# A change to a kernel

A Trainium2 kernel in Tile for eight cores. Each change is traced through the code before it is run; then its result is given, and at the end why.

## The inputs

From the reference program:

~~~python
kernel_name = 'mk_adaln_d2_jaxref_r8_11a483'
~~~

The reference program's inputs, by name, type and shape, before any split over the cores:

~~~text
L0_attn_inputs: bfloat16 [8, 1024, 128]
L0_attn_Wq: bfloat16 [128, 32]
L0_attn_Wk: bfloat16 [128, 32]
L0_attn_Wvdown: bfloat16 [128, 32]
L0_attn_Wvup: bfloat16 [32, 128]
L0_ffn_Wg: bfloat16 [128, 128]
L0_ffn_bg: bfloat16 [128]
L0_ffn_We: bfloat16 [8, 128, 128]
L0_ffn_be: bfloat16 [8, 128]
L0_c: bfloat16 [8, 128]
L0_wmod: bfloat16 [128, 768]
L1_attn_Wq: bfloat16 [128, 128]
L1_attn_Wk: bfloat16 [128, 128]
L1_attn_Wv: bfloat16 [128, 128]
L1_attn_Wout: bfloat16 [128, 128]
L1_attn_bout: bfloat16 [128]
L1_ffn_W1: bfloat16 [8, 512, 128]
L1_ffn_b1: bfloat16 [8, 512]
L1_ffn_W2: bfloat16 [8, 128, 512]
L1_ffn_b2: bfloat16 [8, 128]
L1_c: bfloat16 [8, 128]
L1_wmod: bfloat16 [128, 768]
~~~

## The kernel

This version passes the check below.

~~~python
import heapq
import numpy as np
import concourse.bass as bass
import concourse.tile as tile
from concourse import mybir
F32 = mybir.dt.float32
BF = mybir.dt.bfloat16
F16 = mybir.dt.float16
U32 = mybir.dt.uint32
ALU = mybir.AluOpType
ACTF = mybir.ActivationFunctionType
AX = mybir.AxisListType
ALL8 = ("core_a", "core_b", "hbm")
NEG = -1e30
EPS = 1e-5
def input_shard_spec():
    return {
        "L0_attn_inputs": (ALL8, None, None),
        "L0_c": (ALL8, None),
        "L1_c": (ALL8, None),
        "L1_ffn_W1": (ALL8, None, None),
        "L1_ffn_b1": (ALL8, None),
        "L1_ffn_W2": (ALL8, None, None),
        "L1_ffn_b2": (ALL8, None),
    }
def _constants():
    ident = np.eye(128, dtype=np.float32)
    cmask = np.where(np.arange(128)[None, :] > np.arange(128)[:, None], NEG, 0.0).astype(np.float32)
    iota8 = np.tile(np.arange(8, dtype=np.float32), (128, 1))
    hm = (np.arange(128)[:, None] // 8 == np.arange(16)[None, :]).astype(np.float32)
    return np.concatenate([ident, cmask, iota8, hm], 1).astype(np.float32)
def kernel(tc, ins, outs):
    nc = tc.nc
    out = outs[0]
    V, S, P, T = nc.vector, nc.scalar, nc.gpsimd, nc.tensor
    consts_np = _constants()
    NC = consts_np.shape[1]
    ctab = nc.inline_tensor(consts_np)
    with (
        tc.sbuf_pool(name="w", bufs=1) as w,
        tc.sbuf_pool(name="big", bufs=1) as big,
        tc.sbuf_pool(name="wk", bufs=4) as wk,
        tc.sbuf_pool(name="pp", bufs=4) as pp,
        tc.psum_pool(name="ps", bufs=1) as ps,
    ):
        mode = {"start": True, "n": 0}
        def mt(dt=F32):
            cols = 512 if dt == F32 else 1024
            if mode["start"]:
                mode["n"] += 1
                if mode["n"] % 7 not in (3, 6):
                    return ps.tile([128, cols], dt, name="mx", tag="mx", bufs=5, offset=4096)
            return ps.tile([128, cols], dt, name="m", tag="m", bufs=2, offset=0)
        S.preload_act_table_set("natural_log_exp_and_others")
        wz = w.tile([128, 512], BF, name="wz")
        V.memset(wz[:], 0.0)
        fz = ps.tile([128, 512], F32, name="fz", tag="fz", bufs=1, offset=14336)
        def warm(n):
            for _ in range(n):
                T.matmul(fz[:], lhsT=wz[:, 0:128], rhs=wz[:], start=True, stop=True)
        regions = [tc.manual_schedule(engines={mybir.EngineType.PE})]
        regions[0].__enter__()
        warm(11)
        x = big.tile([128, 8, 128], BF, name="x")
        cst = w.tile([128, NC], F32, name="cst")
        csil = w.tile([128, 2], BF, name="csil")
        wm = [w.tile([128, 768], BF, name=f"wm{i}") for i in range(2)]
        xin = ins["L0_attn_inputs"][0].rearrange("(c p) d -> p c d", p=128)
        nc.sync.dma_start(out=x[:, 0:4, :], in_=xin[:, 0:4, :])
        nc.scalar.dma_start(out=wm[0][:], in_=ins["L0_wmod"][:])
        nc.sync.dma_start(out=csil[:, 0:1], in_=ins["L0_c"][:].rearrange("a p -> p a"))
        nc.scalar.dma_start(out=cst[:], in_=ctab[:])
        nc.sync.dma_start(out=x[:, 4:8, :], in_=xin[:, 4:8, :])
        nc.sync.dma_start(out=csil[:, 1:2], in_=ins["L1_c"][:].rearrange("a p -> p a"))
        wq0 = w.tile([128, 96], BF, name="wq0")
        nc.gpsimd.dma_start(out=wq0[:, 0:32], in_=ins["L0_attn_Wq"][:])
        nc.gpsimd.dma_start(out=wq0[:, 32:64], in_=ins["L0_attn_Wk"][:])
        nc.gpsimd.dma_start(out=wq0[:, 64:96], in_=ins["L0_attn_Wvdown"][:])
        wvup = w.tile([32, 128], BF, name="wvup")
        nc.gpsimd.dma_start(out=wvup[:], in_=ins["L0_attn_Wvup"][:])
        wgb = w.tile([128, 128], BF, name="wgb")
        nc.sync.dma_start(out=wgb[:], in_=ins["L0_ffn_Wg"][:])
        we = w.tile([128, 8, 128], BF, name="we")
        nc.sync.dma_start(out=we[:], in_=ins["L0_ffn_We"][:].rearrange("e d f -> d e f"))
        bgp = w.tile([128, 128], BF, name="bgp")
        bep = w.tile([128, 128], BF, name="bep")
        P.memset(bgp[:], 0.0)
        P.memset(bep[:], 0.0)
        nc.gpsimd.dma_start(out=bgp[0:1, :], in_=ins["L0_ffn_bg"][:].rearrange("(a b) -> a b", a=1))
        nc.gpsimd.dma_start(out=bep[0:8, :], in_=ins["L0_ffn_be"][:])
        wl1 = w.tile([128, 4, 128], BF, name="wl1")
        for n, k in enumerate(("Wq", "Wk", "Wv", "Wout")):
            nc.sync.dma_start(out=wl1[:, n, :], in_=ins["L1_attn_" + k][:])
        nc.sync.dma_start(out=wm[1][:], in_=ins["L1_wmod"][:])
        bout = w.tile([128, 128], BF, name="bout")
        nc.sync.dma_start(out=bout[:], in_=ins["L1_attn_bout"][:].rearrange("(a b) -> a b", a=1).to_broadcast([128, 128]))
        b2b = w.tile([128, 128], BF, name="b2b")
        nc.sync.dma_start(out=b2b[:], in_=ins["L1_ffn_b2"][:].to_broadcast([128, 128]))
        w1 = w.tile([128, 4, 128], BF, name="w1")
        nc.sync.dma_start(out=w1[:], in_=ins["L1_ffn_W1"][0].rearrange("(n p) h -> p n h", p=128))
        w2 = w.tile([128, 512], BF, name="w2")
        nc.sync.dma_start(out=w2[:], in_=ins["L1_ffn_W2"][0])
        b1 = w.tile([128, 4], BF, name="b1")
        nc.sync.dma_start(out=b1[:], in_=ins["L1_ffn_b1"][:].rearrange("a (n p) -> p (a n)", p=128))
        identf = cst[:, 0:128]
        cmf = cst[:, 128:256]
        iota8 = cst[:, 256:264]
        hmf = cst[:, 264:280]
        identb = w.tile([128, 128], BF, name="identb")
        V.tensor_copy(identb[:], identf)
        identh = w.tile([128, 128], F16, name="identh")
        S.copy(identh[:], identf)
        cmb = w.tile([128, 128], BF, name="cmb")
        S.copy(cmb[:], cmf)
        onesb = w.tile([128, 128], BF, name="onesb")
        V.memset(onesb[:], 1.0)
        e0 = w.tile([128, 128], BF, name="e0")
        V.memset(e0[:], 0.0)
        V.memset(e0[0:1, :], 1.0)
        epst = w.tile([128, 1], F32, name="epst")
        V.memset(epst[:], EPS)
        mhalf = w.tile([128, 1], F32, name="mhalf")
        V.memset(mhalf[:], -0.5)
        m8p = w.tile([128, 4, 128], BF, name="m8p")
        def ln_stats(src, n, tag, act):
            mv = wk.tile([128, n, 2], F32, name="mv" + tag)
            for c in range(n):
                st = wk.tile([128, 6], F32, name="st" + tag)
                V.bn_stats(st[:], src(c))
                V.bn_aggr(mv[:, c, :], st[:])
            rs = wk.tile([128, n], F32, name="rs" + tag)
            if act:
                S.activation(rs[:], mv[:, :, 1], ACTF.Ln, bias=epst[:])
                S.activation(rs[:], rs[:], ACTF.Exp, scale=-0.5)
            else:
                P.tensor_scalar(rs[:], mv[:, :, 1], EPS, 1.0, op0=ALU.add, op1=ALU.mult)
                P.tensor_tensor(rs[:], rs[:], mhalf[:, 0:1].to_broadcast([128, n]), op=ALU.pow)
            return mv, rs
        sil = w.tile([128, 2], F32, name="sil")
        sils = w.tile([128, 2, 2], BF, name="sils")
        colm, gate = [], []
        def silu(l):
            sl = slice(l, l + 1)
            S.activation(sil[:, sl], csil[:, sl], ACTF.Exp, scale=-1.0)
            V.tensor_scalar(sil[:, sl], sil[:, sl], 1.0, None, op0=ALU.add)
            V.reciprocal(sil[:, sl], sil[:, sl])
            V.tensor_tensor(sil[:, sl], sil[:, sl], csil[:, sl], op=ALU.mult)
            V.tensor_copy(sils[:, l, 0:1], sil[:, sl])
            V.tensor_tensor(sils[:, l, 1:2], sil[:, sl], sils[:, l, 0:1], op=ALU.subtract)
        def modulation(l):
            pm = mt()
            for n, k in enumerate((0, 1, 3, 4)):
                for j in range(2):
                    T.matmul(pm[:, n:n + 1], lhsT=wm[l][:, 128 * k:128 * k + 128], rhs=sils[:, l, j:j + 1], start=j == 0, stop=j == 1)
            cm = w.tile([128, 4], F32, name=f"colm{l}")
            V.tensor_copy(cm[:, 0:4:2], pm[:, 0:4:2])
            V.tensor_scalar(cm[:, 1:4:2], pm[:, 1:4:2], 1.0, None, op0=ALU.add)
            colm.append(cm)
            silb = w.tile([128, 2, 128], BF, name=f"silb{l}")
            V.tensor_copy(silb[:], sils[:, l, :].rearrange("p (a b) -> p a b", b=1).to_broadcast([128, 2, 128]))
            pg = mt()
            for n, k in enumerate((2, 5)):
                for j in range(2):
                    T.matmul(pg[:, 128 * n:128 * n + 128], lhsT=silb[:, j, :], rhs=wm[l][:, 128 * k:128 * k + 128], start=j == 0, stop=j == 1)
            g = w.tile([128, 256], F32, name=f"gate{l}")
            sg = wk.tile([128, 256], F32, name="sg")
            if l == 0:
                V.tensor_scalar(sg[:], pg[:, 0:256], 0.0, 2.0, op0=ALU.is_ge, op1=ALU.mult)
                V.tensor_scalar(sg[:], sg[:], -1.0, None, op0=ALU.add)
                V.tensor_tensor(g[:], pg[:, 0:256], sg[:], op=ALU.mult)
                V.scalar_tensor_tensor(g[:], g[:], 0.25, sg[:], op0=ALU.max, op1=ALU.mult)
            else:
                gs = wk.tile([128, 256], F32, name="gs", bufs=1)
                S.copy(gs[:], pg[:, 0:256])
                P.tensor_scalar(sg[:], gs[:], 0.0, 2.0, op0=ALU.is_ge, op1=ALU.mult)
                P.tensor_scalar(sg[:], sg[:], -1.0, 1.0, op0=ALU.add, op1=ALU.mult)
                P.tensor_tensor(g[:], gs[:], sg[:], op=ALU.mult)
                P.tensor_scalar(g[:], g[:], 0.25, 1.0, op0=ALU.max, op1=ALU.mult)
                P.tensor_tensor(g[:], g[:], sg[:], op=ALU.mult)
            gate.append(g)
        silu(0)
        modulation(0)
        wq3 = w.tile([128, 96], BF, name="wq3")
        wk3 = w.tile([128, 96], BF, name="wk3")
        P.tensor_copy(wq3[:].rearrange("p (r d) -> p r d", r=3), wq0[:, 0:32].rearrange("p (r d) -> p r d", r=1).to_broadcast([128, 3, 32]))
        P.tensor_copy(wk3[:].rearrange("p (r d) -> p r d", r=3), wq0[:, 32:64].rearrange("p (r d) -> p r d", r=1).to_broadcast([128, 3, 32]))
        pw0 = mt(BF)
        T.transpose(pw0[0:32, 0:128], wq0[:, 64:96], identb[:])
        wvdT = w.tile([32, 128], BF, name="wvdT")
        V.tensor_copy(wvdT[:], pw0[0:32, 0:128])
        pwc = mt()
        T.matmul(pwc[:, 0:128], lhsT=wvdT[:], rhs=wvup[:], start=True, stop=True)
        wc = w.tile([128, 128], F32, name="wc")
        V.tensor_tensor(wc[:], pwc[:, 0:128], gate[0][:, 0:128], op=ALU.mult)
        hT = big.tile([128, 1024], F32, name="hT")
        Qst = big.tile([96, 1024], BF, name="Qst")
        Kst = big.tile([96, 1024], BF, name="Kst")
        Vh = big.tile([128, 8, 128], BF, name="Vh")
        Vl = big.tile([128, 8, 128], BF, name="Vl")
        hh = big.tile([128, 1024], BF, name="hh")
        hl = big.tile([128, 1024], BF, name="hl")
        def norm_t(half):
            sl = slice(512 * half, 512 * half + 512)
            mv, rs = ln_stats(lambda c: x[:, 4 * half + c, :], 4, "a", True)
            pt = mt()
            if half:
                nmr = wk.tile([128, 4], F32, name="nmr")
                V.scalar_tensor_tensor(nmr[:], mv[:, :, 0], -1.0, rs[:], op0=ALU.mult, op1=ALU.mult)
            for cc in range(4):
                c = half * 4 + cc
                xn = wk.tile([128, 128], F32, name="xn")
                if half == 0:
                    V.tensor_scalar(xn[:], x[:, c, :], mv[:, cc, 0:1], rs[:, cc:cc + 1], op0=ALU.subtract, op1=ALU.mult)
                else:
                    S.activation(xn[:], x[:, c, :], ACTF.Identity, scale=rs[:, cc:cc + 1], bias=nmr[:, cc:cc + 1])
                T.transpose(pt[:, 128 * cc:128 * cc + 128], xn[:], identf)
            S.activation(hh[:, sl], pt[:], ACTF.Identity, scale=colm[0][:, 1:2], bias=colm[0][:, 0:1])
            V.tensor_scalar(hT[:, sl], pt[:], colm[0][:, 1:2], colm[0][:, 0:1], op0=ALU.mult, op1=ALU.add)
            (P if half else V).tensor_tensor(hl[:, sl], hT[:, sl], hh[:, sl], op=ALU.subtract)
        Qf = big.tile([32, 512], F32, name="Qf")
        Kf = big.tile([96, 512], F32, name="Kf")
        def proj_qk(half):
            sl = slice(512 * half, 512 * half + 512)
            nq = 96 if half else 32
            pk = mt()
            pq = mt()
            T.matmul(pk[0:96, :], lhsT=wk3[:], rhs=hh[:, sl], start=True, stop=False)
            T.matmul(pq[0:nq, :], lhsT=wq3[:, 0:nq], rhs=hh[:, sl], start=True, stop=False)
            T.matmul(pk[0:96, :], lhsT=wk3[:], rhs=hl[:, sl], start=False, stop=True)
            T.matmul(pq[0:nq, :], lhsT=wq3[:, 0:nq], rhs=hl[:, sl], start=False, stop=True)
            if half:
                S.copy(Kst[:, sl], pk[0:96, :])
                V.tensor_tensor(Kst[64:96, sl], pk[64:96, :], Kst[64:96, sl], op=ALU.subtract)
                S.copy(Qst[:, sl], pq[0:96, :])
                V.tensor_tensor(Qst[32:64, sl], pq[32:64, :], Qst[32:64, sl], op=ALU.subtract)
            else:
                S.copy(Kf[:], pk[0:96, :])
                V.tensor_copy(Qf[:], pq[0:32, :])
        def split_k():
            P.tensor_copy(Kst[:, 0:512], Kf[:])
            P.tensor_tensor(Kst[64:96, 0:512], Kf[64:96, :], Kst[64:96, 0:512], op=ALU.subtract)
        def proj_v(half):
            pv = mt()
            for cc in range(4):
                T.matmul(pv[:, 128 * cc:128 * cc + 128], lhsT=hT[:, 512 * half + 128 * cc:512 * half + 128 * cc + 128], rhs=wc[:], start=True, stop=True)
            vhs = Vh[:, 4 * half:4 * half + 4, :].rearrange("p a b -> p (a b)")
            S.copy(vhs, pv[:])
            V.tensor_tensor(Vl[:, 4 * half:4 * half + 4, :].rearrange("p a b -> p (a b)"), pv[:], vhs, op=ALU.subtract)
        vrb = w.tile([128, 7, 128], F32, name="vrb")
        def v_sums():
            pr = mt()
            for b in range(1, 8):
                T.matmul(pr[:, 0:128], lhsT=onesb[:], rhs=Vh[:, b, :], start=b == 1, stop=b == 7)
            V.tensor_copy(vrb[:, 0, :], pr[:, 0:128])
            cs = w.tile([128, 7, 128], F32, name="cs")
            for a, b in ((1, 4), (4, 7)):
                pr = mt()
                T.matmul(pr[:, 0:128 * (b - a)], lhsT=onesb[:], rhs=Vh[:, a:b, :].rearrange("p a b -> p (a b)"), start=True, stop=True)
                S.copy(cs[:, a:b, :].rearrange("p a b -> p (a b)"), pr[:, 0:128 * (b - a)])
            for i in range(1, 7):
                P.tensor_tensor(vrb[:, i, :], vrb[:, i - 1, :], cs[:, i, :], op=ALU.subtract)
        wgf = w.tile([128, 128], F32, name="wgf")
        P.tensor_copy(wgf[:], wgb[:])
        hm = w.tile([128, 16, 128], BF, name="hm")
        wT = w.tile([128, 4, 128], BF, name="wT")
        boutg = w.tile([128, 128], F32, name="boutg")
        def l1_weights():
            silu(1)
            modulation(1)
            P.tensor_copy(hm[:], hmf.rearrange("p (a b) -> p a b", b=1).to_broadcast([128, 16, 128]))
            pw = mt(BF)
            for n in range(4):
                T.transpose(pw[:, 128 * n:128 * n + 128], wl1[:, n, :], identb[:])
            V.tensor_copy(wT[:, 0:3, :], pw[:, 0:384].rearrange("p (a b) -> p a b", a=3))
            V.tensor_tensor(wT[:, 3, :], pw[:, 384:512], gate[1][:, 0:128], op=ALU.mult)
            P.tensor_tensor(boutg[:], bout[:], gate[1][:, 0:128], op=ALU.mult)
        def ffn_weights(fw):
            pw2 = mt(BF)
            for n in range(4):
                T.transpose(pw2[:, 128 * n:128 * n + 128], w2[:, 128 * n:128 * n + 128], identb[:])
            w2T = w.tile([128, 512], BF, name="w2T")
            V.tensor_copy(w2T[:], pw2[:, 0:512])
            pf = mt()
            for n in range(4):
                T.matmul(pf[:, 0:128], lhsT=w1[:, n, :], rhs=w2T[:, 128 * n:128 * n + 128], start=n == 0, stop=n == 3)
            wf = w.tile([128, 128], BF, name="wf")
            V.tensor_tensor(wf[:], pf[:, 0:128], gate[1][:, 128:256], op=ALU.mult)
            b1b = w.tile([128, 4, 128], BF, name="b1b")
            P.tensor_copy(b1b[:], b1[:].rearrange("p (a b) -> p a b", b=1).to_broadcast([128, 4, 128]))
            pb = mt()
            for n in range(4):
                T.matmul(pb[:, 0:128], lhsT=b1b[:, n, :], rhs=w2T[:, 128 * n:128 * n + 128], start=n == 0, stop=n == 3)
            bff = w.tile([128, 128], F32, name="bff")
            V.tensor_tensor(bff[:], pb[:, 0:128], b2b[:], op=ALU.add)
            P.tensor_tensor(bff[:], bff[:], gate[1][:, 128:256], op=ALU.mult)
            fw[0], fw[1] = wf, bff
        SC = float(32 ** -0.5)
        x2 = big.tile([128, 8, 128], F32, name="x2")
        x2b = big.tile([128, 8, 128], F32, name="x2b")
        QT = big.tile([128, 16, 1024], BF, name="QT")
        KT = big.tile([128, 1024], BF, name="KT")
        V1 = big.tile([128, 8, 16, 9], BF, name="V1")
        def l0_chunk(i, early):
            def evac(o_, i_):
                if early:
                    S.copy(o_, i_)
                else:
                    V.tensor_copy(o_, i_)
            def evac_mod(o_, i_, sc, bi):
                if early:
                    S.activation(o_, i_, ACTF.Identity, scale=sc, bias=bi)
                else:
                    V.tensor_scalar(o_, i_, sc, bi, op0=ALU.mult, op1=ALU.add)
            qs = slice(128 * i, 128 * i + 128)
            W = 128 * (i + 1)
            S2 = wk.tile([128, 1024], F32, name="S2", bufs=3)
            m = wk.tile([128, 2], F32, name="mx")
            npc = (W + 511) // 512
            for pc in range(npc):
                w0, w1_ = 512 * pc, min(W, 512 * pc + 512)
                n = w1_ - w0
                pS = mt()
                last = pc == npc - 1
                if i < 4:
                    T.matmul(pS[:, 0:n], lhsT=Qf[:, qs], rhs=Kf[0:32, 0:n], start=True, stop=False)
                else:
                    T.matmul(pS[:, 0:n], lhsT=Qst[:, qs], rhs=Kst[:, w0:w1_], start=True, stop=not last)
                if last:
                    T.matmul(pS[:, n - 128:n], lhsT=identb[:], rhs=cmb[:], start=False, stop=True)
                tz = wk.tile([128, 512], BF, name="tz")
                V.tensor_scalar(tz[:, 0:n], pS[:, 0:n], 0.0, NEG, op0=ALU.is_equal, op1=ALU.mult)
                V.tensor_tensor_reduce(S2[:, w0:w1_], in0=pS[:, 0:n], in1=tz[:, 0:n], scale=1.0,
                                       scalar=(-3e38 if pc == 0 else m[:, 0:1]), op0=ALU.add, op1=ALU.max,
                                       accum_out=m[:, pc:pc + 1])
            mx = m[:, npc - 1:npc]
            nm = wk.tile([128, 1], F32, name="nm")
            V.tensor_scalar(nm[:], mx, -SC, 0.0, op0=ALU.mult, op1=ALU.add)
            yield
            l = wk.tile([128, 1], F32, name="l")
            Pr = wk.tile([128, 1024], F16, name="Pr", bufs=3)
            S.activation(Pr[:, 0:W], S2[:, 0:W], ACTF.Exp, scale=SC, bias=nm[:], accum_out=l[:])
            f = wk.tile([128, 1], F32, name="f")
            P.tensor_scalar(f[:], mx, -1e29, 1.0, op0=ALU.is_lt, op1=ALU.mult)
            if i < 7:
                l2 = wk.tile([128, 1], F32, name="l2")
                P.tensor_scalar(l2[:], f[:], float(1024 - W), l[:], op0=ALU.mult, op1=ALU.add)
                l = l2
            yield
            pt = mt(F16)
            for b in range(i + 1):
                T.transpose(pt[:, 128 * b:128 * b + 128], Pr[:, 128 * b:128 * b + 128], identh[:])
            PT = wk.tile([128, 1024], F16, name="PT", bufs=3)
            evac(PT[:, 0:W], pt[:, 0:W])
            yield
            pa = mt()
            for b in range(i + 1):
                T.matmul(pa[:, 0:128], lhsT=PT[:, 128 * b:128 * b + 128], rhs=Vh[:, b, :], start=b == 0, stop=False)
                T.matmul(pa[:, 0:128], lhsT=PT[:, 128 * b:128 * b + 128], rhs=Vl[:, b, :], start=False, stop=b == i)
            rl = wk.tile([128, 1], F32, name="rl")
            V.reciprocal(rl[:], l[:])
            x1 = wk.tile([128, 128], F32, name="x1")
            if i < 7:
                A = wk.tile([128, 128], F32, name="A")
                V.scalar_tensor_tensor(A[:], vrb[:, i, :], f[:], pa[:, 0:128], op0=ALU.mult, op1=ALU.add)
                V.scalar_tensor_tensor(x1[:], A[:], rl[:], x[:, i, :], op0=ALU.mult, op1=ALU.add)
            else:
                V.scalar_tensor_tensor(x1[:], pa[:, 0:128], rl[:], x[:, i, :], op0=ALU.mult, op1=ALU.add)
            mv, rs = ln_stats(lambda c: x1[:], 1, "b", early)
            xn = wk.tile([128, 128], F32, name="xn2")
            V.tensor_scalar(xn[:], x1[:], mv[:, 0, 0:1], rs[:], op0=ALU.subtract, op1=ALU.mult)
            yield
            pt = mt()
            T.transpose(pt[:, 0:128], xn[:], identf)
            h2 = wk.tile([128, 128], F32, name="h2")
            evac_mod(h2[:], pt[:, 0:128], colm[0][:, 3:4], colm[0][:, 2:3])
            h2b = wk.tile([128, 128], BF, name="h2b")
            P.tensor_copy(h2b[:], h2[:])
            yield
            pl = mt()
            T.matmul(pl[:, 0:128], lhsT=h2[:], rhs=wgf[:], start=True, stop=False)
            T.matmul(pl[:, 0:128], lhsT=e0[:], rhs=bgp[:], start=False, stop=True)
            mx8 = wk.tile([128, 8], F32, name="mx8")
            V.max(mx8[:], pl[:, 0:128])
            ix8 = wk.tile([128, 8], U32, name="ix8")
            V.max_index(ix8[:], mx8[:], pl[:, 0:128])
            ng = wk.tile([128, 1], F32, name="ng")
            V.tensor_scalar(ng[:], mx8[:, 0:1], -1.0, 0.0, op0=ALU.mult, op1=ALU.add)
            yield
            je = wk.tile([128, 128], F32, name="je")
            pz = wk.tile([128, 1], F32, name="pz")
            S.activation(je[:], pl[:, 0:128], ACTF.Exp, bias=ng[:], accum_out=pz[:])
            pr_ = wk.tile([128, 1], F32, name="pr_")
            V.reciprocal(pr_[:], pz[:])
            V.tensor_single_scalar(ix8[:, 0:1], ix8[:, 0:1], 7, op=ALU.bitwise_and)
            ixf = wk.tile([128, 1], F32, name="ixf")
            V.tensor_copy(ixf[:], ix8[:, 0:1])
            m8 = wk.tile([128, 8], F32, name="m8")
            V.tensor_scalar(m8[:], iota8, ixf[:], pr_[:], op0=ALU.is_equal, op1=ALU.mult)
            mp = m8p[:, i % 4, :]
            P.tensor_copy(mp[:, 0:8], m8[:])
            yield
            pmt = mt(BF)
            T.transpose(pmt[:, 0:128], mp, identb[:])
            m8T = wk.tile([128, 128], BF, name="m8T")
            evac(m8T[:], pmt[:, 0:128])
            gm = wk.tile([128, 8, 128], BF, name="gm")
            for hf in range(2):
                pg = mt()
                T.matmul(pg[:], lhsT=h2b[:], rhs=we[:, 4 * hf:4 * hf + 4, :].rearrange("p a b -> p (a b)"), start=True, stop=True)
                if early and hf:
                    for e in range(4, 8):
                        S.activation(gm[:, e, :], pg[:, 128 * e - 512:128 * e - 384], ACTF.Copy, scale=m8[:, e:e + 1])
                    continue
                V.tensor_tensor(gm[:, 4 * hf:4 * hf + 4, :], pg[:].rearrange("p (a b) -> p a b", a=4),
                                m8[:, 4 * hf:4 * hf + 4].rearrange("p (a b) -> p a b", b=1).to_broadcast([128, 4, 128]),
                                op=ALU.mult)
            yield
            py = mt()
            for e in range(8):
                T.matmul(py[:, 0:128], lhsT=identb[:], rhs=gm[:, e, :], start=e == 0, stop=False)
            T.matmul(py[:, 0:128], lhsT=m8T[:], rhs=bep[:], start=False, stop=True)
            yg = wk.tile([128, 128], F32, name="yg")
            V.scalar_tensor_tensor(yg[:], py[:, 0:128], 0.0, gate[0][:, 128:256], op0=ALU.max, op1=ALU.mult)
            V.tensor_tensor(x2[:, i, :], yg[:], x1[:], op=ALU.add)
            P.tensor_tensor(x2b[:, i, :], x2[:, i, :], boutg[:], op=ALU.add)
            mv, rs = ln_stats(lambda c: x2[:, i, :], 1, "c", early)
            xb = wk.tile([128, 128], BF, name="xb")
            V.tensor_scalar(xb[:], x2[:, i, :], mv[:, 0, 0:1], rs[:], op0=ALU.subtract, op1=ALU.mult)
            yield
            ptb = mt(BF)
            T.transpose(ptb[:, 0:128], xb[:], identb[:])
            hb = wk.tile([128, 128], BF, name="hb")
            evac_mod(hb[:], ptb[:, 0:128], colm[1][:, 1:2], colm[1][:, 0:1])
            yield
            pqk = mt()
            T.matmul(pqk[:, 0:128], lhsT=wT[:, 0, :], rhs=hb[:], start=True, stop=True)
            T.matmul(pqk[:, 128:256], lhsT=wT[:, 1, :], rhs=hb[:], start=True, stop=True)
            T.matmul(pqk[:, 256:384], lhsT=hb[:], rhs=wT[:, 2, :], start=True, stop=True)
            qb = wk.tile([128, 128], BF, name="qb")
            evac(qb[:], pqk[:, 0:128])
            evac(KT[:, qs], pqk[:, 128:256])
            evac(V1[:, i, :, 0:8], pqk[:, 256:384].rearrange("p (h d) -> p h d", h=16))
            for eng, h0 in ((V, 0), (P, 10)):
                h1 = 10 if h0 == 0 else 16
                eng.tensor_tensor(QT[:, h0:h1, qs], qb[:].rearrange("p (a b) -> p a b", a=1).to_broadcast([128, h1 - h0, 128]), hm[:, h0:h1, :], op=ALU.mult)
        SC1 = float(8 ** -0.5)
        mine = big.tile([128, 8, 128], BF, name="mine")
        def exps(pS):
            Pt = pp.tile([128, 1024], BF, name="Pt")
            S.activation(Pt[:], pS[:], ACTF.Exp, scale=SC1)
            return Pt
        def tail(i, acc, co, last):
            a3 = acc[:, co:co + 144].rearrange("p (h d) -> p h d", h=16)
            r16 = wk.tile([128, 16], F32, name="r16")
            V.reciprocal(r16[:], a3[:, :, 8])
            an = wk.tile([128, 16, 8], BF, name="an")
            V.tensor_tensor(an[:], a3[:, :, 0:8], r16[:].rearrange("p (a b) -> p a b", b=1).to_broadcast([128, 16, 8]), op=ALU.mult)
            yield
            pt = mt(BF)
            T.transpose(pt[:, 0:128], an[:].rearrange("p a b -> p (a b)"), identb[:])
            aT = wk.tile([128, 128], BF, name="aT")
            V.tensor_copy(aT[:], pt[:, 0:128])
            yield
            py = mt()
            T.matmul(py[:, 0:128], lhsT=aT[:], rhs=wT[:, 3, :], start=True, stop=True)
            x3 = wk.tile([128, 128], F32, name="x3")
            V.tensor_tensor(x3[:], py[:, 0:128], x2b[:, i, :], op=ALU.add)
            mv, rs = ln_stats(lambda c: x3[:], 1, "d", last)
            x3b = wk.tile([128, 128], F32, name="x3b")
            P.tensor_tensor(x3b[:], x3[:], fw[1][:], op=ALU.add)
            xb = wk.tile([128, 128], BF, name="xb2")
            V.tensor_scalar(xb[:], x3[:], mv[:, 0, 0:1], rs[:], op0=ALU.subtract, op1=ALU.mult)
            yield
            ptb = mt(BF)
            T.transpose(ptb[:, 0:128], xb[:], identb[:])
            hb = wk.tile([128, 128], BF, name="hb2")
            V.tensor_scalar(hb[:], ptb[:, 0:128], colm[1][:, 3:4], colm[1][:, 2:3], op0=ALU.mult, op1=ALU.add)
            yield
            pz_ = mt()
            T.matmul(pz_[:, 0:128], lhsT=hb[:], rhs=fw[0][:], start=True, stop=True)
            V.tensor_tensor(mine[:, i, :], pz_[:, 0:128], x3b[:], op=ALU.add)
            if i in (2, 5):
                gather(i - 2, i + 1)
            elif i > 5:
                gather(i, i + 1)
        def gather(c0, c1):
            n = c1 - c0
            ev = big.tile([128, 8, n * 128], BF, name=f"every{c0}")
            mh = mine[:, c0:c1, :].rearrange("p a b -> p (a b)")
            with tc.collective(replica_groups=[list(range(8))], shared_outs=[ev[:]], sems=1) as cc:
                (recv,) = cc.sems
                inc = cc.remote_dma_broadcast_einops(ev[:], mh, remote_sem=recv, repeat="R p f -> S p R f")
                cc.wait_inc(recv, inc, acquire=[ev[:]])
            for c in range(n):
                nc.sync.dma_start(out=out[:, 128 * (c0 + c):128 * (c0 + c) + 128, :].rearrange("r p d -> p r d"),
                                  in_=ev[:, :, 128 * c:128 * c + 128])
        accs = {}
        pend = []
        done = {}
        def pv(t):
            qc, kc, h0, Pt = t
            acc, co, first = accs[qc]
            for jj in range(8):
                h = h0 + jj
                st = accs["fresh"].pop(id(acc), False)
                T.matmul(acc[:, co + 9 * h:co + 9 * h + 9], lhsT=Pt[:, 128 * jj:128 * jj + 128], rhs=V1[:, kc, h, :],
                         start=st, stop=done[qc] == 15 and jj == 7, skip_group_check=True)
            done[qc] += 1
            if done[qc] == 16:
                finish_chunk(qc)
        accs["fresh"] = {}
        def finish_chunk(qc):
            g = tail(qc, accs[qc][0], accs[qc][1], qc == 7)
            for dt in TAIL:
                at(clock["t"] + dt, lambda: next(g, None))
        def open_acc(qcs):
            acc = ps.tile([128, 512], F32, name="acc", tag="acc", bufs=2, offset=12288)
            accs["fresh"][id(acc)] = True
            for n, qc in enumerate(qcs):
                accs[qc] = (acc, 144 * n, n == 0)
                done[qc] = 0
        def unit(u):
            qc, kc, h0 = u
            pS = ps.tile([128, 1024], F32, name="pS", tag="S", bufs=2, offset=4096)
            for jj in range(2):
                T.matmul(pS[:, 512 * jj:512 * jj + 512], lhsT=KT[:, 128 * kc:128 * kc + 128],
                         rhs=QT[:, h0 + 4 * jj:h0 + 4 * jj + 4, 128 * qc:128 * qc + 128], start=True, stop=True)
            Pt = exps(pS)
            pend.append((qc, kc, h0, Pt))
            if len(pend) > 2:
                pv(pend.pop(0))
        heap = []
        clock = {"t": 0.0, "seq": 0}
        TAIL = (0.0, 1.2, 2.4, 5.0, 6.2)
        EARLY = (0.0, 1.2, 1.8, 2.5, 5.7, 6.4, 7.3, 8.0, 9.8, 12.0, 12.6)
        LATE = (0.0, 3.8, 5.6, 7.0, 10.6, 11.8, 14.0, 15.8, 18.0, 21.0, 22.2)
        T0 = 24.5
        START = (9.8, 11.3, 14.0, 20.0, 32.0, 46.0, 59.0, 71.0)
        UNIT = 0.95
        def at(t, fn):
            clock["seq"] += 1
            heapq.heappush(heap, (t, clock["seq"], fn))
        def run():
            while heap:
                t, _, fn = heapq.heappop(heap)
                clock["t"] = t
                fn()
        pairs = []
        for t in range(6):
            pairs += [(q, t) for q in range(t)] + [(t, k) for k in range(t + 1)]
        pairs += [(q, k) for q in range(6) for k in (6, 7)]
        pairs += [(q, k) for q in (6, 7) for k in range(8)]
        units = [(q, k, h0) for q, k in pairs for h0 in (0, 8)]
        def issue(u):
            if u[0] not in accs:
                open_acc({0: (0, 1, 2), 3: (3, 4, 5)}.get(u[0], (u[0],)))
            unit(u)
            if u == units[-1]:
                while pend:
                    pv(pend.pop(0))
        fw = {}
        norm_t(0)
        warm(4)
        at(7.2, lambda: proj_qk(0))
        at(8.3, lambda: norm_t(1))
        at(8.6, lambda: proj_v(0))
        at(10.8, lambda: proj_v(1))
        at(10.9, lambda: P.memset(m8p[:], 0.0))
        at(12.0, v_sums)
        at(13.0, l1_weights)
        at(14.0, lambda: P.memset(V1[:], 1.0))
        at(14.1, split_k)
        at(19.0, lambda: proj_qk(1))
        for n in range(17):
            at(7.5 + n, lambda: warm(2))
        for i in range(8):
            g = l0_chunk(i, i < 3)
            for dt in (EARLY if i < 3 else LATE):
                at(START[i] + dt, lambda g=g: next(g, None))
        def steady():
            mode["start"] = False
            regions.append(tc.manual_schedule(engines={mybir.EngineType.Activation}))
            regions[1].__enter__()
        at(T0 - 0.01, steady)
        at(T0 + 10.0, lambda: ffn_weights(fw))
        ready = [START[i] + (EARLY if i < 3 else LATE)[-1] + 0.05 for i in range(8)]
        tu = T0
        for u in units:
            tu = max(tu + UNIT, ready[u[0]], ready[u[1]])
            at(tu, lambda u=u: issue(u))
        run()
        for m in reversed(regions):
            m.__exit__(None, None, None)
~~~

## The check

Each version is built for the chip and then run in the instruction-level simulator with its race detector on. The run must end, and the outputs must be finite and agree with the reference within bounds. A version can fail by a data race, a semaphore race, a deadlock, NaN or inf, wrong values, a read of memory that it has not written, or a refusal by the build. The simulator fills memory that was never written with NaN and refuses most reads of bytes that still belong to an earlier tile. Tile gives a tile its slot at its first write; tiles of one tag take their slots in the order in which the code first writes them, while other ready work may be reordered; a deadlock over slots is found when the kernel is built.

## Change 1, to the kernel above

~~~diff
--- before.py
+++ after.py
@@ -60,6 +60,8 @@
                 T.matmul(fz[:], lhsT=wz[:, 0:128], rhs=wz[:], start=True, stop=True)
         regions = [tc.manual_schedule(engines={mybir.EngineType.PE})]
         regions[0].__enter__()
+        front = tc.manual_schedule(engines={mybir.EngineType.DVE, mybir.EngineType.Activation})
+        front.__enter__()
         warm(11)
         x = big.tile([128, 8, 128], BF, name="x")
         cst = w.tile([128, NC], F32, name="cst")
@@ -107,11 +109,8 @@
         iota8 = cst[:, 256:264]
         hmf = cst[:, 264:280]
         identb = w.tile([128, 128], BF, name="identb")
-        V.tensor_copy(identb[:], identf)
         identh = w.tile([128, 128], F16, name="identh")
-        S.copy(identh[:], identf)
         cmb = w.tile([128, 128], BF, name="cmb")
-        S.copy(cmb[:], cmf)
         onesb = w.tile([128, 128], BF, name="onesb")
         V.memset(onesb[:], 1.0)
         e0 = w.tile([128, 128], BF, name="e0")
@@ -156,6 +155,7 @@
             V.tensor_copy(cm[:, 0:4:2], pm[:, 0:4:2])
             V.tensor_scalar(cm[:, 1:4:2], pm[:, 1:4:2], 1.0, None, op0=ALU.add)
             colm.append(cm)
+        def modulation_gate(l):
             silb = w.tile([128, 2, 128], BF, name=f"silb{l}")
             V.tensor_copy(silb[:], sils[:, l, :].rearrange("p (a b) -> p a b", b=1).to_broadcast([128, 2, 128]))
             pg = mt()
@@ -178,20 +178,22 @@
                 P.tensor_scalar(g[:], g[:], 0.25, 1.0, op0=ALU.max, op1=ALU.mult)
                 P.tensor_tensor(g[:], g[:], sg[:], op=ALU.mult)
             gate.append(g)
+        stats = [None, None]
+        stats[0] = ln_stats(lambda c: x[:, c, :], 4, "a", True)
         silu(0)
-        modulation(0)
         wq3 = w.tile([128, 96], BF, name="wq3")
         wk3 = w.tile([128, 96], BF, name="wk3")
         P.tensor_copy(wq3[:].rearrange("p (r d) -> p r d", r=3), wq0[:, 0:32].rearrange("p (r d) -> p r d", r=1).to_broadcast([128, 3, 32]))
         P.tensor_copy(wk3[:].rearrange("p (r d) -> p r d", r=3), wq0[:, 32:64].rearrange("p (r d) -> p r d", r=1).to_broadcast([128, 3, 32]))
-        pw0 = mt(BF)
-        T.transpose(pw0[0:32, 0:128], wq0[:, 64:96], identb[:])
-        wvdT = w.tile([32, 128], BF, name="wvdT")
-        V.tensor_copy(wvdT[:], pw0[0:32, 0:128])
-        pwc = mt()
-        T.matmul(pwc[:, 0:128], lhsT=wvdT[:], rhs=wvup[:], start=True, stop=True)
         wc = w.tile([128, 128], F32, name="wc")
-        V.tensor_tensor(wc[:], pwc[:, 0:128], gate[0][:, 0:128], op=ALU.mult)
+        def v_weights():
+            pw0 = mt(BF)
+            T.transpose(pw0[0:32, 0:128], wq0[:, 64:96], identb[:])
+            wvdT = w.tile([32, 128], BF, name="wvdT")
+            V.tensor_copy(wvdT[:], pw0[0:32, 0:128])
+            pwc = mt()
+            T.matmul(pwc[:, 0:128], lhsT=wvdT[:], rhs=wvup[:], start=True, stop=True)
+            V.tensor_tensor(wc[:], pwc[:, 0:128], gate[0][:, 0:128], op=ALU.mult)
         hT = big.tile([128, 1024], F32, name="hT")
         Qst = big.tile([96, 1024], BF, name="Qst")
         Kst = big.tile([96, 1024], BF, name="Kst")
@@ -199,43 +201,48 @@
         Vl = big.tile([128, 8, 128], BF, name="Vl")
         hh = big.tile([128, 1024], BF, name="hh")
         hl = big.tile([128, 1024], BF, name="hl")
-        def norm_t(half):
-            sl = slice(512 * half, 512 * half + 512)
-            mv, rs = ln_stats(lambda c: x[:, 4 * half + c, :], 4, "a", True)
-            pt = mt()
-            if half:
-                nmr = wk.tile([128, 4], F32, name="nmr")
-                V.scalar_tensor_tensor(nmr[:], mv[:, :, 0], -1.0, rs[:], op0=ALU.mult, op1=ALU.mult)
-            for cc in range(4):
-                c = half * 4 + cc
-                xn = wk.tile([128, 128], F32, name="xn")
-                if half == 0:
-                    V.tensor_scalar(xn[:], x[:, c, :], mv[:, cc, 0:1], rs[:, cc:cc + 1], op0=ALU.subtract, op1=ALU.mult)
-                else:
-                    S.activation(xn[:], x[:, c, :], ACTF.Identity, scale=rs[:, cc:cc + 1], bias=nmr[:, cc:cc + 1])
-                T.transpose(pt[:, 128 * cc:128 * cc + 128], xn[:], identf)
-            S.activation(hh[:, sl], pt[:], ACTF.Identity, scale=colm[0][:, 1:2], bias=colm[0][:, 0:1])
-            V.tensor_scalar(hT[:, sl], pt[:], colm[0][:, 1:2], colm[0][:, 0:1], op0=ALU.mult, op1=ALU.add)
-            (P if half else V).tensor_tensor(hl[:, sl], hT[:, sl], hh[:, sl], op=ALU.subtract)
         Qf = big.tile([32, 512], F32, name="Qf")
         Kf = big.tile([96, 512], F32, name="Kf")
-        def proj_qk(half):
+        wqf = w.tile([128, 32], F32, name="wqf")
+        wkf = w.tile([128, 96], F32, name="wkf")
+        P.tensor_copy(wkf[:], wk3[:])
+        P.tensor_copy(wqf[:], wq3[:, 0:32])
+        def normed(half):
+            mv, rs = stats[half]
+            xs = []
+            for cc in range(4):
+                xn = wk.tile([128, 128], F32, name="xn", bufs=8)
+                V.tensor_scalar(xn[:], x[:, 4 * half + cc, :], mv[:, cc, 0:1], rs[:, cc:cc + 1], op0=ALU.subtract, op1=ALU.mult)
+                xs.append(xn)
+            return xs
+        def norm_t(half, xs):
             sl = slice(512 * half, 512 * half + 512)
-            nq = 96 if half else 32
+            pt = mt()
+            for cc in range(4):
+                T.transpose(pt[:, 128 * cc:128 * cc + 128], xs[cc][:], identf)
+            S.activation(hT[:, sl], pt[:], ACTF.Identity, scale=colm[0][:, 1:2], bias=colm[0][:, 0:1])
+        def proj_qk0():
+            pk = mt()
+            pq = mt()
+            T.matmul(pk[0:96, :], lhsT=wkf[:], rhs=hT[:, 0:512], start=True, stop=True)
+            T.matmul(pq[0:32, :], lhsT=wqf[:], rhs=hT[:, 0:512], start=True, stop=True)
+            S.copy(Kf[:], pk[0:96, :])
+            V.tensor_copy(Qf[:], pq[0:32, :])
+        def proj_qk1():
+            sl = slice(512, 1024)
+            P.tensor_copy(hh[:, sl], hT[:, sl])
+            P.tensor_tensor(hl[:, sl], hT[:, sl], hh[:, sl], op=ALU.subtract)
+            yield
             pk = mt()
             pq = mt()
             T.matmul(pk[0:96, :], lhsT=wk3[:], rhs=hh[:, sl], start=True, stop=False)
-            T.matmul(pq[0:nq, :], lhsT=wq3[:, 0:nq], rhs=hh[:, sl], start=True, stop=False)
+            T.matmul(pq[0:96, :], lhsT=wq3[:], rhs=hh[:, sl], start=True, stop=False)
             T.matmul(pk[0:96, :], lhsT=wk3[:], rhs=hl[:, sl], start=False, stop=True)
-            T.matmul(pq[0:nq, :], lhsT=wq3[:, 0:nq], rhs=hl[:, sl], start=False, stop=True)
-            if half:
-                S.copy(Kst[:, sl], pk[0:96, :])
-                V.tensor_tensor(Kst[64:96, sl], pk[64:96, :], Kst[64:96, sl], op=ALU.subtract)
-                S.copy(Qst[:, sl], pq[0:96, :])
-                V.tensor_tensor(Qst[32:64, sl], pq[32:64, :], Qst[32:64, sl], op=ALU.subtract)
-            else:
-                S.copy(Kf[:], pk[0:96, :])
-                V.tensor_copy(Qf[:], pq[0:32, :])
+            T.matmul(pq[0:96, :], lhsT=wq3[:], rhs=hl[:, sl], start=False, stop=True)
+            S.copy(Kst[:, sl], pk[0:96, :])
+            V.tensor_tensor(Kst[64:96, sl], pk[64:96, :], Kst[64:96, sl], op=ALU.subtract)
+            S.copy(Qst[:, sl], pq[0:96, :])
+            V.tensor_tensor(Qst[32:64, sl], pq[32:64, :], Qst[32:64, sl], op=ALU.subtract)
         def split_k():
             P.tensor_copy(Kst[:, 0:512], Kf[:])
             P.tensor_tensor(Kst[64:96, 0:512], Kf[64:96, :], Kst[64:96, 0:512], op=ALU.subtract)
@@ -267,6 +274,7 @@
         def l1_weights():
             silu(1)
             modulation(1)
+            modulation_gate(1)
             P.tensor_copy(hm[:], hmf.rearrange("p (a b) -> p a b", b=1).to_broadcast([128, 16, 128]))
             pw = mt(BF)
             for n in range(4):
@@ -559,20 +567,34 @@
                 while pend:
                     pv(pend.pop(0))
         fw = {}
-        norm_t(0)
-        warm(4)
-        at(7.2, lambda: proj_qk(0))
-        at(8.3, lambda: norm_t(1))
-        at(8.6, lambda: proj_v(0))
-        at(10.8, lambda: proj_v(1))
-        at(10.9, lambda: P.memset(m8p[:], 0.0))
-        at(12.0, v_sums)
-        at(13.0, l1_weights)
-        at(14.0, lambda: P.memset(V1[:], 1.0))
-        at(14.1, split_k)
-        at(19.0, lambda: proj_qk(1))
-        for n in range(17):
-            at(7.5 + n, lambda: warm(2))
+        modulation(0)
+        xs = [normed(0)]
+        warm(3)
+        norm_t(0, xs[0])
+        V.tensor_copy(identb[:], identf)
+        stats[1] = ln_stats(lambda c: x[:, 4 + c, :], 4, "e", True)
+        warm(2)
+        modulation_gate(0)
+        xs.append(normed(1))
+        v_weights()
+        S.copy(cmb[:], cmf)
+        S.copy(identh[:], identf)
+        proj_qk0()
+        norm_t(1, xs[1])
+        front.__exit__(None, None, None)
+        warm(2)
+        proj_v(0)
+        at(START[0] + 1.2, lambda: proj_v(1))
+        at(START[0] + 1.3, lambda: P.memset(m8p[:], 0.0))
+        at(START[0] + 2.6, v_sums)
+        at(START[0] + 3.6, l1_weights)
+        at(START[0] + 4.0, lambda: P.memset(V1[:], 1.0))
+        at(START[0] + 4.1, split_k)
+        qk1 = proj_qk1()
+        at(START[0] + 4.2, lambda: next(qk1, None))
+        at(START[0] + 9.0, lambda: next(qk1, None))
+        for n in range(14):
+            at(START[0] + n, lambda: warm(2))
         for i in range(8):
             g = l0_chunk(i, i < 3)
             for dt in (EARLY if i < 3 else LATE):
~~~

### Trace

1. The diff, hunk by hunk.
 - `front = tc.manual_schedule(...)` fixes the code order of DVE and Activation until `front.__exit__`.
 - The `identb`, `identh` and `cmb` copies move to the tail of the code.
 - `modulation` splits into `modulation` and `modulation_gate`.
 - `stats[0]` is computed early, and `v_weights` wraps the `pw0`/`pwc`/`wc` work.
 - `norm_t` and `proj_qk` become `normed`, `norm_t(half, xs)`, `proj_qk0` and the generator `proj_qk1`. New tiles are `wqf` [128,32] and `wkf` [128,96] F32; `xn` gets `bufs=8`; the tag suffix "e" is new; `nmr` goes away.
 - `l1_weights` adds `modulation_gate(1)`.
 - The start sequence is inlined, and the remaining events move to `START[0] + ...`.

2. Front region, slots. Could code order on PE, DVE and Activation form a cycle? The eight `xn` tiles have eight slots, so `normed(1)` never waits on a transpose. `mt()` in order: `pm` n=1 mx, `pt` 2 mx, `pg` 3 m, `pw0` 4 mx, `pwc` 5 mx, `pk` 6 m, `pq` 7 mx, second `pt` 8 mx. The sixth mx tile reuses `pm`, whose readers, the two `cm` writes, come earlier in the code. `proj_v(0)` (n=9, mx) reuses the first `pt`, read by the `hT` activation earlier in the code. The four `st` writes per call have four slots. Every wait points backward in code order, so there is no cycle.

3. Moved constants. `identb` is first read by `T.transpose(pw0[0:32, 0:128], ...)` in `v_weights`, after `V.tensor_copy(identb[:], identf)`. `cmb` and `identh` are first read in `l0_chunk`, which runs inside `run()`, later than both copies. Closed.

4. Gates. `v_weights` and chunk 0 read `gate[0]`; `modulation_gate(0)` appends it before `v_weights`. `modulation_gate(1)` runs inside `l1_weights` before the `gate[1]` reads there. The lists `colm` and `gate` keep layer 0 first. Closed.

5. `hh`, `hl` and the projections. Columns 0:512 of `hh`/`hl` are now never written; is there a reader? `proj_qk1` uses `sl = slice(512, 1024)` only, and `proj_qk0` reads `hT`, `wkf` and `wqf`, all F32. The outputs are [96,512] and [32,512] F32, one bank each, and both accumulation groups open and stop in their own tile. The GpSimd copies `wkf[:]` and `wqf[:]` read `wk3` and `wq3`, written just above by GpSimd, all in SBUF. `hT` half 1 is written by `norm_t(1, xs[1])` before `proj_qk1` starts. Closed.

6. Space. Per partition, tags taken at 32-byte granularity:
 - `big`: 86,272 B.
 - `w`: 35,488 B with `wqf` and `wkf`.
 - `wk`: about 75,520 B with `xn` at eight slots.
 - `pp`: 8,192 B.
 
 The sum is about 205,472 B. The Trainium skill's SBUF page gives about 208 KiB usable, 212,992 B. It fits by about 7 KiB.

7. Event times, now with numbers. `START[0]` is 9.8.
 - `proj_v(1)` at 11.0, `m8p` memset at 11.1.
 - `v_sums` at 12.4, `l1_weights` at 13.4.
 - `V1` memset at 13.8, `split_k` at 13.9.
 - `proj_qk1` stages at 14.0 and 18.8.
 
 Chunk 0 uses `EARLY`: its stages run at 9.8, 11.0, 11.6, 12.3, 15.5, 16.2, 17.1, 17.8, 19.6, 21.8 and 22.4.

8. Which reads of chunk 0 meet these writers? `mp` is written at 17.1, after the `m8p` memset. `boutg` is read at 19.6, after `l1_weights`. `colm[1]` is read at 21.8, and `V1` is written at 22.4 after its memset. `Vh[:, 0, :]` and `Vl[:, 0, :]` are read at 12.3, after `proj_v(0)`. These close.

9. One read remains: `vrb`. The generator's yields place scores in the call at +0.0, `Exp` at +1.2, the `Pr` transposes at +1.8, and the `pa` stage at +2.5. With `i = 0 < 7` that fourth stage issues `V.scalar_tensor_tensor(A[:], vrb[:, i, :], f[:], pa[:, 0:128], ...)`. Its time is 9.8 + 2.5 = 12.3. The only writer of `vrb[:, 0, :]` is `V.tensor_copy(vrb[:, 0, :], pr[:, 0:128])` in `v_sums`, now at 9.8 + 2.6 = 12.4.

10. Could the heap still run `v_sums` first? `heapq` orders by time before sequence number, and 12.3 is below 12.4 by far more than rounding. Before the change `v_sums` stood at 12.0, ahead of 12.3. No earlier line touches `vrb`; it is only declared with `w.tile`. So the read is issued in code before any write of the tile.

11. Could the dependency tracker reorder it? Tile records a read-after-write only against a writer already in the access history. Here the history of `vrb` is empty at the read, and the later copy becomes a write after a read. No edge puts the copy first. The slot also belongs to `vrb` only from its first write, so the read meets bytes that `vrb` never wrote.

12. Other chunks: chunk 1 reads `vrb[:, 1, :]` at 11.3 + 2.5 = 13.8, after 12.4, and chunk 2 at 16.5. Chunks 4 to 7 read `Kst`/`Qst` half 1 from 32.0 on, after 18.8, and `split_k` ran at 13.9. Only chunk 0 is affected.

13. Post-steady order. The held tile `pl` of chunk 3 and the m tiles after 24.49 keep their times, and all moved events fall before 24.49, so no new hold crosses into the Activation-ordered region.

14. Weighing. The front region, the new F32 projections and the space close. The `vrb` read in chunk 0 is certain on every schedule, since it is fixed by code order. Forecast: a read of a tile that has not been written, met at `vrb[:, 0, :]`; if it were let through, NaN in `A` would follow.

Verdict before the run: it reads memory that it has not written, or goes out of bounds (chance of passing: 3 in 100).

### Result

The version read memory that it had not written, or went out of bounds.

~~~text
concourse.bass_interp.WorkerFailure: Worker process crashed during simulation: 1 (exit code 1), 2 (exit code 1), 3 (exit code 1), 4 (exit code 1), 5 (exit code 1), 6 (exit code 1), 7 (exit code 1), 8 (exit code 1)
Worker 1 raised RuntimeError: Attempt to read data for sbuf tensor vrb_227 (id: 54) accessed memory that's uninitialized
(The other workers' errors are in this exception's `raised`, and on stderr.)
~~~

## Trying a fix

Step 9 found this fault: the message's `vrb_227` is the tile `vrb`, which chunk 0 reads at 12.3 while `v_sums` first writes it at 12.4. The repair tried here places `v_sums` before 12.3 and after `proj_v(1)` at 11.0, which completes the `Vh` it sums.

~~~diff
--- before.py
+++ after.py
@@ -587,5 +587,5 @@
         at(START[0] + 1.2, lambda: proj_v(1))
         at(START[0] + 1.3, lambda: P.memset(m8p[:], 0.0))
-        at(START[0] + 2.6, v_sums)
+        at(START[0] + 2.4, v_sums)
         at(START[0] + 3.6, l1_weights)
         at(START[0] + 4.0, lambda: P.memset(V1[:], 1.0))
~~~

At 12.2 `v_sums` writes `vrb` before the read at 12.3, with both halves of `Vh` written. Its three PSUM tiles become numbers 14 to 16 and the `pa` tile number 17, an m tile whose slot comes from number 10, read earlier in the code. Later numbers and the space stay equal. What remains is a value or race fault that the early stop hid. Chance of passing: 87 in 100.

The patched version passed the check.

The run confirms that the write of `vrb` now precedes chunk 0's read and that no other fault shows in the simulator; the patched version was not run on a chip. The patch cures the fault. It gives up only the order in which the matmuls of `v_sums` followed chunk 0's `pa` matmuls: on the code-ordered PE queue they now stand ahead. The margin is 0.1, and `START[0]` moves both events alike, so for chunk 0 the fourth entry of `EARLY`, 2.5, must not fall below 2.4.

## Why change 1 failed

Deciding rule, from the code: `heapq` pops by time, and a pop is where instructions are written into the program, so an event's time sets the code order of its reads and writes. In the kernel that passed first, `at(12.0, v_sums)` protected the read.

A chip (not run) would read whatever bytes lie there and report nothing. By the code they are multiplied by `f`, so rows with `f` = 1, or NaN or inf bytes, give a wrong `A`; finite bytes with `f` = 0 drop out.

The trace in hindsight. The forecast before the run of change 1 was right. Steps 9 and 10 decided it. The recount agrees with them, as it does with the slot order of step 2 and the stage times of steps 7 and 8. Step 11 leans on how the builder records dependencies, which no printed line shows; the message bears out its outcome, since the build went through and the read met unwritten bytes. The pass of the patched version supports the conclusion of step 6 that the tiles fit, and the front region, in the simulator only.

To carry over. When a change moves events in a time-ordered issue heap, compare, for each tile whose writer or reader moved, the time of its first write with that of the earliest stage that reads it, splitting generator stages at their yields and settling equal times by the sequence number; here 2.6 against 2.5 put the read first.
